# A change to a kernel

A Trainium2 kernel in Tile for eight cores. Each change is traced through the code before it is run; then its result is given, and at the end why.

## The reference

~~~python
import numpy as np
import jax
import jax.numpy as jnp
def _softmax(x, axis=-1):
    return jax.nn.softmax(x, axis=axis)
def _gelu(x):
    return jax.nn.gelu(x, approximate=True)
def _silu(x):
    return jax.nn.silu(x)
def _sigmoid(x):
    return jax.nn.sigmoid(x)
def _layernorm(x, axis=-1, eps=1e-05):
    m = jnp.mean(x, axis=axis, keepdims=True)
    v = jnp.var(x, axis=axis, keepdims=True)
    return (x - m) / jnp.sqrt(v + eps)
def _scatter_add(tgt, idx, src, axis=0):
    return tgt.at[idx].add(src)
def _segment_sum(src, seg, n):
    return jax.ops.segment_sum(src, seg, n)
kernel_name = 'mk_prb_d1_jaxref_r4_046dae'
def setup_float32(seed: int=0):
    np.random.seed(seed)
    _w = jnp.asarray
    def _L0_attn_setup():
        import jax, jax.numpy as jnp
        import numpy as np
        D_MODEL = 1024
        N_HEADS = 32
        HEAD_DIM = D_MODEL // N_HEADS
        CLIP_QKV = 8.0
        ALIBI_BIAS_MAX = 8.0
        LN_EPS = 1e-05
        def _alibi_slopes(n_heads: int, bias_max: float) -> jnp.ndarray:
            next_pow2 = 2 ** int(np.ceil(np.log2(n_heads)))
            m = np.arange(1, next_pow2 + 1, dtype=np.float32) * (bias_max / next_pow2)
            slopes = 1.0 / np.power(2.0, m)
            if next_pow2 != n_heads:
                slopes = np.concatenate([slopes[1::2], slopes[::2]])[:n_heads]
            return jnp.asarray(slopes)
        def _layer_norm(x, w, b):
            mu = jnp.mean(x, axis=-1, keepdims=True)
            var = jnp.mean(jnp.square(x - mu), axis=-1, keepdims=True)
            return (x - mu) * jax.lax.rsqrt(var + LN_EPS) * w + b
        key = jax.random.key(0)
        ks = jax.random.split(key, 3)
        B, S = (1, 512)
        hidden_states = jax.random.normal(ks[0], (B, S, D_MODEL), dtype=jnp.float32)
        Wqkv = jax.random.normal(ks[1], (3 * D_MODEL, D_MODEL), dtype=jnp.float32) * 0.02
        Wout = jax.random.normal(ks[2], (D_MODEL, D_MODEL), dtype=jnp.float32) * 0.02
        return {'hidden_states': hidden_states, 'Wqkv': Wqkv, 'q_ln_w': jnp.ones((D_MODEL,), jnp.float32), 'q_ln_b': jnp.zeros((D_MODEL,), jnp.float32), 'k_ln_w': jnp.ones((D_MODEL,), jnp.float32), 'k_ln_b': jnp.zeros((D_MODEL,), jnp.float32), 'Wout': Wout}
    _L0_attn_in = _L0_attn_setup()
    def _L0_ffn_setup():
        import jax, jax.numpy as jnp
        import numpy as np
        def binarize_weight(W):
            alpha = jnp.mean(jnp.abs(W), axis=tuple(range(1, W.ndim)), keepdims=True)
            return alpha * jnp.sign(W)
        key = jax.random.key(0)
        k1, k2, k3 = jax.random.split(key, 3)
        B, S, D_IN, D_OUT = (4, 512, 1024, 1024)
        x = jax.random.normal(k1, (B, S, D_IN), dtype=jnp.float32)
        weight_real = jax.random.normal(k2, (D_OUT, D_IN), dtype=jnp.float32)
        bias = jax.random.normal(k3, (D_OUT,), dtype=jnp.float32)
        return {'x': x, 'weight_real': weight_real, 'bias': bias}
    _L0_ffn_in = _L0_ffn_setup()
    _d = {'L0_attn_hidden_states': _L0_attn_in['hidden_states'], 'L0_attn_Wqkv': _L0_attn_in['Wqkv'], 'L0_attn_q_ln_w': _L0_attn_in['q_ln_w'], 'L0_attn_q_ln_b': _L0_attn_in['q_ln_b'], 'L0_attn_k_ln_w': _L0_attn_in['k_ln_w'], 'L0_attn_k_ln_b': _L0_attn_in['k_ln_b'], 'L0_attn_Wout': _L0_attn_in['Wout'], 'L0_ffn_weight_real': _L0_ffn_in['weight_real'], 'L0_ffn_bias': _L0_ffn_in['bias']}
    _x0 = _d['L0_attn_hidden_states']
    _d['L0_attn_hidden_states'] = jax.random.normal(jax.random.fold_in(jax.random.key(0), 1), (2, 1024, 1024), dtype=_x0.dtype)
    del _x0
    return _d
def reference_float32(L0_attn_hidden_states, L0_attn_Wqkv, L0_attn_q_ln_w, L0_attn_q_ln_b, L0_attn_k_ln_w, L0_attn_k_ln_b, L0_attn_Wout, L0_ffn_weight_real, L0_ffn_bias):
    def _L0_attn_ref(hidden_states, Wqkv, q_ln_w, q_ln_b, k_ln_w, k_ln_b, Wout):
        import jax, jax.numpy as jnp
        import numpy as np
        D_MODEL = 1024
        N_HEADS = 32
        HEAD_DIM = D_MODEL // N_HEADS
        CLIP_QKV = 8.0
        ALIBI_BIAS_MAX = 8.0
        LN_EPS = 1e-05
        def _alibi_slopes(n_heads: int, bias_max: float) -> jnp.ndarray:
            next_pow2 = 2 ** int(np.ceil(np.log2(n_heads)))
            m = np.arange(1, next_pow2 + 1, dtype=np.float32) * (bias_max / next_pow2)
            slopes = 1.0 / np.power(2.0, m)
            if next_pow2 != n_heads:
                slopes = np.concatenate([slopes[1::2], slopes[::2]])[:n_heads]
            return jnp.asarray(slopes)
        def _layer_norm(x, w, b):
            mu = jnp.mean(x, axis=-1, keepdims=True)
            var = jnp.mean(jnp.square(x - mu), axis=-1, keepdims=True)
            return (x - mu) * jax.lax.rsqrt(var + LN_EPS) * w + b
        B, S, _ = hidden_states.shape
        qkv = jnp.einsum('bsd,ed->bse', hidden_states, Wqkv)
        qkv = jnp.clip(qkv, -CLIP_QKV, CLIP_QKV)
        q, k, v = jnp.split(qkv, [D_MODEL, 2 * D_MODEL], axis=-1)
        q = _layer_norm(q, q_ln_w, q_ln_b)
        k = _layer_norm(k, k_ln_w, k_ln_b)
        q = q.reshape(B, S, N_HEADS, HEAD_DIM)
        k = k.reshape(B, S, N_HEADS, HEAD_DIM)
        v = v.reshape(B, S, N_HEADS, HEAD_DIM)
        scale = HEAD_DIM ** (-0.5)
        scores = jnp.einsum('bqhd,bkhd->bhqk', q, k) * scale
        slopes = _alibi_slopes(N_HEADS, ALIBI_BIAS_MAX)
        pos = jnp.arange(S)
        rel = (pos[None, :] - pos[:, None]).astype(jnp.float32)
        scores = scores + slopes[None, :, None, None] * rel[None, None]
        causal = pos[None, :] <= pos[:, None]
        scores = jnp.where(causal[None, None], scores, jnp.float32(-1e+30))
        probs = jax.nn.softmax(scores, axis=-1)
        out = jnp.einsum('bhqk,bkhd->bqhd', probs, v).reshape(B, S, D_MODEL)
        return jnp.einsum('bsd,ed->bse', out, Wout)
    def _L0_ffn_ref(x, weight_real, bias):
        import jax, jax.numpy as jnp
        import numpy as np
        def binarize_weight(W):
            alpha = jnp.mean(jnp.abs(W), axis=tuple(range(1, W.ndim)), keepdims=True)
            return alpha * jnp.sign(W)
        W = binarize_weight(weight_real)
        return jnp.einsum('bsi,oi->bso', x, W) + bias
    x = L0_attn_hidden_states
    xn = _layernorm(x, axis=-1)
    x = x + _L0_attn_ref(xn, L0_attn_Wqkv, L0_attn_q_ln_w, L0_attn_q_ln_b, L0_attn_k_ln_w, L0_attn_k_ln_b, L0_attn_Wout) + _L0_ffn_ref(xn, L0_ffn_weight_real, L0_ffn_bias)
    return x
_drawn_inputs = setup_float32
def setup_float32(seed=0):
    import zlib
    import numpy as np
    out = dict(_drawn_inputs(seed))
    spreads = {'L0_attn_q_ln_w': (1.0, 0.6),
     'L0_attn_q_ln_b': (0.0, 0.8),
     'L0_attn_k_ln_w': (1.0, 0.6),
     'L0_attn_k_ln_b': (0.0, 0.8)}
    factors = {'L0_attn_Wqkv': 8.0, 'L0_attn_Wout': 8.0}
    for name, (base, spread) in spreads.items():
        noise = np.random.default_rng([zlib.crc32(name.encode()), seed]).standard_normal(out[name].shape)
        drawn = base * np.exp(spread * noise) if base else spread * noise
        out[name] = jnp.asarray(drawn.astype(out[name].dtype))
    for name, factor in factors.items():
        out[name] = (out[name] * factor).astype(out[name].dtype)
    return out
def setup_inputs():
    return {k: jnp.asarray(v).astype(jnp.bfloat16) for k, v in setup_float32(0).items()}
def reference(**inputs):
    out = reference_float32(**{k: v.astype(jnp.float32) for k, v in inputs.items()})
    return jax.tree.map(lambda v: v.astype(jnp.bfloat16), out)
~~~

## The kernel

This version passes the check below.

~~~python
import numpy as np
import ml_dtypes
from contextlib import ExitStack
from concourse import act_sets, bass, mybir
BF = mybir.dt.bfloat16
F32 = mybir.dt.float32
AF = mybir.ActivationFunctionType
OP = mybir.AluOpType
AX = mybir.AxisListType
LN_EXP_SET = next(i for i, a in enumerate(act_sets.SETS) if a.name == "natural_log_exp_and_others")
P = 128
S = 1024
D = 1024
NB = 8
NCH = 4
HPC = 8
DT = 8
ISQ = 32.0 ** -0.5
EPS = 1e-5
MASK = -1e30
SAFE = 75.0 ** 2 / ISQ ** 2
GROUP8 = [list(range(8))]
ARRIVE = {
    "x0": 2.8, "x1": 3.7, "w0": 4.5, "w1": 5.3, "w2": 6.1, "w3": 6.9, "x2": 8.5, "x3": 8.5, "tab": 9.0, "tri": 9.2,
    "w4": 11.0, "w5": 11.0, "ln": 12.0, "x4": 13.6, "x5": 13.6, "x6": 15.2, "x7": 15.2, "w6": 16.8, "w7": 16.8,
    "w8": 18.4, "w9": 18.4, "bias": 18.6,
}
PRIORITY = {
    "ex1": -13.3, "ex2": -2.0, "ex3": 108.8, "ffn0": -29.7, "ffn1": -40.6, "ffn2": 28.1, "fw0": -6.0, "fw1": 34.9,
    "fw2": -28.8, "fw3": 20.6, "fw4": 4.7, "fw5": -46.8, "fw6": -71.0, "fw8": 87.8, "fw9": -136.1, "fx0": -42.1,
    "fx1": -8.0, "fx2": -6.2, "fx3": 2.4, "fx4": -31.4, "fx5": 40.5, "fx6": 49.8, "hd00": 48.4, "hd01": 3.5,
    "hd10": -46.2, "hd11": -52.8, "hd20": 11.5, "hd21": -19.6, "hd30": 15.4, "hd31": 25.7, "merge01": 82.6,
    "merge11": -21.8, "merge20": -42.7, "merge30": 234.0, "merge31": 38.3, "out0": 98.0, "out1": 335.1,
    "out2": 546.0, "out3": -5.2, "qk0": -11.5, "qk1": -100.2, "qk2": 12.5, "qk3": 41.6, "qk4": 15.6, "qk5": 126.6,
    "qk6": 10.3, "qk7": -8.3, "v0": 3.2, "v1": 101.5, "v2": -1.0, "v3": -122.1,
}
ACT_NORM = [False, False, False, False, True, True, True, True]
def input_shard_spec():
    four = ("core_b", "hbm")
    return {
        "L0_attn_hidden_states": ("core_a", None, None),
        "L0_attn_Wout": (four, None),
        "L0_ffn_weight_real": (four, None),
        "L0_ffn_bias": (four,),
        "L0_attn_q_ln_w": (four,),
        "L0_attn_q_ln_b": (four,),
        "L0_attn_k_ln_w": (four,),
        "L0_attn_k_ln_b": (four,),
    }
def _split3(a):
    bf = ml_dtypes.bfloat16
    a = a.astype(np.float32)
    hi = a.astype(bf)
    r = a - hi.astype(np.float32)
    mid = r.astype(bf)
    lo = (r - mid.astype(np.float32)).astype(bf)
    return np.stack([hi, mid, lo], -1)
def _alibi_table():
    slopes = 2.0 ** (-(np.arange(1, 33, dtype=np.float32) * np.float32(0.25)))
    pos = np.arange(S, dtype=np.float32)
    t = np.zeros((8, P, NB, HPC, 3), ml_dtypes.bfloat16)
    for core in range(8):
        for h in range(HPC):
            t[core, :, :, h, :] = (
                _split3(np.float32(slopes[(core % 4) * HPC + h] / ISQ) * pos).reshape(NB, P, 3).transpose(1, 0, 2)
            )
    return t.reshape(8, P, NB * HPC * 3)
def _spread(tc, out, in_, stream):
    with tc.collective(replica_groups=GROUP8, shared_outs=[out], sems=1, stream=stream) as cc:
        (recv,) = cc.sems
        inc = cc.remote_dma_broadcast_einops(out, in_, remote_sem=recv, repeat="R p f -> S p R f")
        cc.wait_inc(recv, inc, acquire=[out])
class Plan:
    LAT = {"PE": 0.2, "ACT": 0.16, "DVE": 0.15, "POOL": 0.15, "DMA": 0.6, "LOAD": 0.1}
    def __init__(self, slots):
        self.ops = []
        self.slots = slots
    def add(self, eng, cost, fn=None, deps=(), acq=None, rel=(), tag=None):
        engs = {eng: cost} if isinstance(eng, str) else dict(zip(eng, cost))
        o = dict(engs=engs, fn=fn, deps=[d for d in deps if d is not None], acq=acq, rel=list(rel), bias=PRIORITY.get(tag, 0.0),
                 n=len(self.ops), out=[])
        for d in o["deps"]:
            d["out"].append(o)
        self.ops.append(o)
        return o
    def solve(self):
        order = sorted(self.ops, key=lambda o: -o["n"])
        for o in order:
            tail = max((q["rank"] for q in o["out"]), default=0.0)
            o["rank"] = tail + min(o["engs"].values()) + self.LAT[next(iter(o["engs"]))] + o["bias"]
        free = {}
        pool = {k: [0.0] * n for k, n in self.slots.items()}
        wait = {o["n"]: len(o["deps"]) for o in self.ops}
        cand = [o for o in self.ops if not o["deps"]]
        for o in cand:
            o["ready"] = 0.0
        result = []
        while cand:
            best = None
            for o in cand:
                r = o["ready"]
                if o["acq"]:
                    if not pool[o["acq"]]:
                        continue
                    r = max(r, min(pool[o["acq"]]))
                for e, cost in o["engs"].items():
                    t = max(r, free.get(e, 0.0))
                    key = (round(t, 3), -o["rank"], cost)
                    if best is None or key < best[0]:
                        best = (key, o, e, t, cost)
            assert best, "no op can run"
            _, o, e, t, cost = best
            cand.remove(o)
            o["eng"], o["t"], o["end"] = e, t, t + cost
            free[e] = t + cost
            if o["acq"]:
                p = pool[o["acq"]]
                p.remove(min(p))
            for k in o["rel"]:
                pool[k].append(t + cost + self.LAT[e])
            result.append(o)
            for q in o["out"]:
                wait[q["n"]] -= 1
                if wait[q["n"]] == 0:
                    q["ready"] = max(d["end"] + (0.0 if d["eng"] == "PE" and "PE" in q["engs"] else self.LAT[d["eng"]]) for d in q["deps"])
                    cand.append(q)
        assert len(result) == len(self.ops)
        result.sort(key=lambda o: (o["t"], o["n"]))
        return result
    def emit(self):
        for o in self.solve():
            if o["fn"]:
                o["fn"](o["eng"])
def kernel(tc, ins, outs):
    nc = tc.nc
    out = outs[0]
    x = ins["L0_attn_hidden_states"]
    wqkv = ins["L0_attn_Wqkv"]
    pid = nc.sync.partition_id()
    grp = pid % 4
    pid_v = nc.vector.partition_id()
    base_v = (pid_v // 4) * 4
    col_v = (pid_v % 4) * 256
    pid_t = nc.tensor.partition_id()
    base_t = (pid_t // 4) * 4
    table = nc.inline_tensor(_alibi_table(), name="alibi_table")
    tri_d = nc.inline_tensor(
        np.tile(np.tril(np.full((P, P), MASK, np.float32), -1), (1, 2)).astype(ml_dtypes.bfloat16), name="tri_const"
    )
    ident_d = nc.inline_tensor(np.eye(P, dtype=ml_dtypes.bfloat16), name="ident_const")
    with ExitStack() as st:
        con = st.enter_context(tc.sbuf_pool(name="con", bufs=1))
        wk = st.enter_context(tc.sbuf_pool(name="wk", bufs=2))
        w2 = st.enter_context(tc.sbuf_pool(name="w2", bufs=2))
        w3 = st.enter_context(tc.sbuf_pool(name="w3", bufs=3))
        w8 = st.enter_context(tc.sbuf_pool(name="w8", bufs=8))
        w4 = st.enter_context(tc.sbuf_pool(name="w4", bufs=4))
        pp = st.enter_context(tc.sbuf_pool(name="pp", bufs=6))
        psM = st.enter_context(tc.psum_pool(name="psM", bufs=3))
        psO = st.enter_context(tc.psum_pool(name="psO", bufs=1))
        ident = con.tile([P, P], BF, name="ident")
        xs = con.tile([P, NB, D], BF, name="xs")
        wraw = con.tile([P, 10, D], BF, name="wraw")
        xv = x[0].rearrange("(n p) d -> p n d", p=P)
        wf = ins["L0_ffn_weight_real"]
        wo = ins["L0_attn_Wout"]
        lnb = con.tile([P, 2, 512], BF, name="lnb")
        zero = con.tile([P, 512], BF, name="zero")
        nc.vector.memset(zero[:], 0.0)
        pad = con.tile([P, NB, 2, HPC, 64], BF, name="pad")
        tab = con.tile([P, NB, HPC, 3], BF, name="tab")
        tri = con.tile([P, 2 * P], BF, name="tri")
        ones = con.tile([HPC, 1], BF, name="ones")
        nc.vector.memset(ones[:], 1.0)
        biasb = con.tile([P, 256], BF, name="biasb")
        part = con.tile([P, NB, 256], F32, name="part")
        def load_x(i, n):
            nc.sync.dma_start(out=xs[:, i:i + n, :], in_=xv[:, i:i + n, :])
        def load_w(part, j, n):
            nc.sync.dma_start(
                out=wraw[:, 2 * part + j:2 * part + j + n, :],
                in_=wqkv[bass.ds(grp * 256 + part * 1024 + j * P, n * P), :].rearrange("(j p) d -> p j d", p=P),
            )
        load_x(0, 1)
        nc.sync.dma_start(out=ident[:], in_=ident_d[:, :])
        load_x(1, 1)
        load_w(0, 0, 1)
        load_w(0, 1, 1)
        load_w(1, 0, 1)
        load_w(1, 1, 1)
        load_x(2, 2)
        nc.sync.dma_start(out=tab[:].rearrange("p a h s -> p (a h s)"),
                          in_=table[bass.ds(pid, 1), :, :].rearrange("o p f -> (o p) f"))
        nc.sync.dma_start(out=tri[:], in_=tri_d[:, :])
        load_w(2, 0, 2)
        for t, nm in enumerate(("q_ln_w", "k_ln_w", "q_ln_b", "k_ln_b")):
            nc.sync.dma_start(
                out=lnb[:, t // 2, (t % 2) * 256:(t % 2) * 256 + 256],
                in_=ins["L0_attn_" + nm][:].unsqueeze(0).broadcast_to([P, 256]),
            )
        load_x(4, 2)
        load_x(6, 2)
        nc.sync.dma_start(out=wraw[:, 6:8, :], in_=wf.rearrange("(j p) d -> p j d", p=P))
        nc.sync.dma_start(out=wraw[:, 8:10, :], in_=wo.rearrange("(j p) d -> p j d", p=P))
        nc.sync.dma_start(out=biasb[:], in_=ins["L0_ffn_bias"][:].unsqueeze(0).broadcast_to([P, 256]))
        nc.gpsimd.memset(pad[:, :, :, :, 32:64].rearrange("p a t h d -> p (a t) h d"), 0.0)
        nc.gpsimd.memset(pad[:, :, 0, :, 32:35], 1.0)
        nc.gpsimd.memset(pad[:, :, 1, :, 35:40], 1.0)
        nc.gpsimd.tensor_copy(pad[:, :, 1, :, 32:35], tab[:])
        nc.gpsimd.tensor_scalar(pad[:, :, 0, :, 35:38], tab[:], -1.0, None, OP.mult)
        epsb = con.tile([P, 1], F32, name="epsb")
        nc.vector.memset(epsb[:], EPS)
        nc.scalar.add_instruction(
            mybir.InstLoadActFuncSet(
                name=nc.get_next_instruction_name(), engine=mybir.EngineType.Activation,
                act_func_set_id=LN_EXP_SET, ins=[], outs=[],
            )
        )
        vaug = con.tile([P, NB, HPC, 33], BF, name="vaug")
        nc.gpsimd.memset(vaug[:], 1.0)
        xnT = con.tile([P, DT, S], BF, name="xnT")
        wT = con.tile([P, DT, 10 * P], BF, name="wT")
        QT = con.tile([P, 4, S], BF, name="QT")
        KT = con.tile([P, 4, S], BF, name="KT")
        T = {}
        plan = Plan({"te": 4, "pm": 3, "sp": 2, "O": 1, "pt": 6, "xn": 4, "oall": 4, "allf": 3, "junk": 2, "nrm": 4, "osb": 4, "ot": 4, "fin": 4, "dma": 1})
        add = plan.add
        def load(n, at):
            return add("LOAD", 0.0, None, (), None, ()), at
        arrive = {}
        def arrival(key, at):
            o = add("LOAD:" + key, at)
            plan.LAT["LOAD:" + key] = 0.1
            arrive[key] = o
        for k, at in ARRIVE.items():
            arrival(k, at)
        EV = ("DVE", "ACT")
        EVC = (0.62, 0.92)
        def copy_on(e, dst, src):
            if e == "ACT":
                nc.scalar.copy(dst, src)
            else:
                nc.vector.tensor_copy(dst, src)
        def flip(key, src, dst, c0, deps, early, rel=()):
            def pe(_):
                pool, nm = (T["psE"], "te") if early else (psM, "pm")
                tp = T["tp", key] = pool.tile([P, DT, P], BF, name=nm)
                for d in range(DT):
                    nc.tensor.transpose(tp[:, d, :], src()[:, d * P:(d + 1) * P], ident[:])
            def ev(e):
                copy_on(e, dst[:, :, c0:c0 + P], T.pop(("tp", key))[:])
            slot = "te" if early else "pm"
            a = add("PE", 0.53, pe, deps, acq=slot, rel=rel)
            return add(EV, EVC, ev, [a], rel=[slot], tag="f" + key)
        def rstd_ops(dep, src, shape, name, scale=1.0):
            def ln(_):
                T[name + "l"] = w8.tile(shape, F32, name=name[0] + "l")
                nc.scalar.activation(T[name + "l"][:], src(), AF.Ln, bias=epsb[:], scale=scale)
            def ex(_):
                T[name + "r"] = w8.tile(shape, F32, name=name[0] + "r")
                nc.scalar.activation(T[name + "r"][:], T[name + "l"][:], AF.Exp, scale=-0.5)
            a = add("ACT", 0.19, ln, [dep])
            return add("ACT", 0.1, ex, [a])
        def norm(i, act):
            xb = xs[:, i, :]
            mu = {}
            if not act:
                def bn1(h):
                    def f(_):
                        if h == 0:
                            T["xbn", i] = w8.tile([P, 2, 6], F32, name="xbn")
                        nc.vector.bn_stats(T["xbn", i][:, h, :], xb[:, h * 512:(h + 1) * 512])
                    return f
                def ag(_):
                    T["xmv", i] = w8.tile([P, 2], F32, name="xmv")
                    nc.vector.bn_aggr(T["xmv", i][:], T["xbn", i][:].rearrange("p a b -> p (a b)"))
                a = add("DVE", 0.6, bn1(0), [arrive["x%d" % i]])
                a = add("DVE", 0.6, bn1(1), [a, arrive["x%d" % i]])
                a = add("DVE", 0.08, ag, [a])
                r = rstd_ops(a, lambda: T["xmv", i][:, 1:2], [P, 1], "x%d" % i)
                mean = lambda: T["xmv", i][:, 0:1]
            else:
                def s1(_):
                    T["xsm", i] = w8.tile([P, 4], F32, name="xsm")
                    T["junk", i] = wk.tile([P, D], BF, name="junk")
                    nc.scalar.activation(T["junk", i][:], xb, AF.Copy, accum_out=T["xsm", i][:, 0:1])
                def s2(_):
                    t = T["xsm", i]
                    nc.vector.tensor_scalar(t[:, 1:2], t[:, 0:1], 1.0 / D, None, OP.mult)
                    nc.vector.tensor_scalar(t[:, 2:3], t[:, 0:1], -1.0 / D, None, OP.mult)
                def s3(_):
                    t = T["xsm", i]
                    nc.scalar.activation(T["junk", i][:], xb, AF.Square, bias=t[:, 2:3], accum_out=t[:, 3:4])
                a = add("ACT", 1.04, s1, [arrive["x%d" % i]], acq="junk")
                a = add("DVE", 0.14, s2, [a])
                a = add("ACT", 1.04, s3, [a], rel=["junk"])
                r = rstd_ops(a, lambda: T["xsm", i][:, 3:4], [P, 1], "x%d" % i, 1.0 / D)
                mean = lambda: T["xsm", i][:, 1:2]
            def ap(_):
                T["xn", i] = w4.tile([P, D], BF, name="xn")
                nc.vector.tensor_scalar(T["xn", i][:], xb, mean(), T["x%dr" % i][:], OP.subtract, OP.mult)
            return add("DVE", 0.46, ap, [r], acq="xn")
        def spread(key, pool, shape, dt, nm, src, stream, slot, cost, deps, rel=()):
            def f(_):
                T[key] = pool.tile([P, 8] + shape, dt, name=nm)
                _spread(tc, T[key][:], src(), stream)
            a = add("POOL", 0.95, f, deps, acq=slot)
            return add("DMA", cost, None, [a], rel=rel)
        xnT_ok = {}
        for i in range(NB):
            n = norm(i, ACT_NORM[i])
            xnT_ok[i] = flip("x%d" % i, lambda i=i: T["xn", i][:], xnT, i * P, [n], i < 4, rel=["xn"])
        w_ok = {}
        for j in range(6):
            w_ok[j] = flip("w%d" % j, lambda j=j: wraw[:, j, :], wT, j * P, [arrive["w%d" % j]], True)
        asum = con.tile([P, 4], F32, name="asum")
        for j in (6, 7):
            def ab(_, j=j):
                T["fj", j] = wk.tile([P, D], BF, name="junk")
                nc.scalar.activation(T["fj", j][:], wraw[:, j, :], AF.Abs, accum_out=asum[:, j - 6:j - 5])
            def al(_, j=j):
                nc.vector.tensor_scalar(asum[:, j - 4:j - 3], asum[:, j - 6:j - 5], 1.0 / D, None, OP.mult)
            def sg(_, j=j):
                nc.scalar.activation(wraw[:, j, :], wraw[:, j, :], AF.Sign)
            def sc(_, j=j):
                nc.vector.tensor_scalar(wraw[:, j, :], wraw[:, j, :], asum[:, j - 4:j - 3], None, OP.mult)
            a = add("ACT", 1.04, ab, [arrive["w%d" % j]], acq="junk", rel=["junk"])
            b = add("DVE", 0.07, al, [a])
            c_ = add("ACT", 0.95, sg, [a])
            d_ = add("DVE", 0.4, sc, [b, c_])
            w_ok[j] = flip("w%d" % j, lambda j=j: wraw[:, j, :], wT, j * P, [d_], False)
        for j in (8, 9):
            w_ok[j] = flip("w%d" % j, lambda j=j: wraw[:, j, :], wT, j * P, [arrive["w%d" % j]], False)
        def proj(key, i, w0, n, off, deps, first, per):
            last = None
            for d0 in range(0, DT, per):
                def f(_, d0=d0):
                    if first and d0 == 0:
                        T[key] = psM.tile([P, 512], F32, name="pm")
                    for d in range(d0, d0 + per):
                        nc.tensor.matmul(
                            T[key][:, off:off + n], lhsT=xnT[:, d, i * P:(i + 1) * P], rhs=wT[:, d, w0:w0 + n],
                            start=(d == 0), stop=(d == DT - 1),
                        )
                last = add("PE", per * n * 0.00052, f, deps if last is None else [last],
                           acq="pm" if first and d0 == 0 else None)
            return last
        def clip(dst, src):
            nc.vector.tensor_scalar(dst, src, 8.0, -8.0, OP.min, OP.max)
        kt_ok, qt_ok, v_ok, part_ok, safe_ok = {}, {}, {}, {}, {}
        def shift(c, ps):
            for b in range(2):
                i = 2 * c + b
                n = (i + 1) * P
                for h in range(HPC):
                    r = slice(64 * (h % 2), 64 * (h % 2) + 64)
                    mx = T["mx"][:, h, :]
                    for e in range(0, n, 512):
                        m = min(512, n - e)
                        last = e + m == n
                        if last:
                            nc.tensor.matmul(ps[:, m - P:m], lhsT=tri[:, 0:P], rhs=ident[:], start=True, stop=False,
                                             skip_group_check=True)
                        if m > P or not last:
                            w = m - P if last else m
                            nc.tensor.matmul(ps[:, 0:w], lhsT=QT[r, h // 2, i * P:(i + 1) * P],
                                             rhs=KT[r, h // 2, e:e + w], start=True, stop=True, skip_group_check=True)
                        if last:
                            nc.tensor.matmul(ps[:, m - P:m], lhsT=QT[r, h // 2, i * P:(i + 1) * P],
                                             rhs=KT[r, h // 2, n - P:n], start=False, stop=True, skip_group_check=True)
                        nc.vector.reduce_max(mx[:, 2:3] if e else mx[:, 1:2], ps[:, 0:m], axis=AX.X)
                    if n > 512:
                        nc.vector.tensor_tensor(mx[:, 1:2], mx[:, 1:2], mx[:, 2:3], OP.max)
                m = T["mx"][:, :, 1:2]
                hi, lo = pad[:, i, 0, :, 38:39], pad[:, i, 0, :, 39:40]
                nc.vector.tensor_scalar(hi, m, -1.0, None, OP.mult)
                nc.vector.scalar_tensor_tensor(lo, m, -1.0, hi, OP.mult, OP.subtract)
            tp = ps[:, :].bitcast(BF).rearrange("p (r t) -> p r t", r=4)
            for b in range(2):
                for pr in range(4):
                    nc.tensor.transpose(
                        tp[:, pr, b * P:(b + 1) * P],
                        pad[:, 2 * c + b, 0, 2 * pr:2 * pr + 2, :].rearrange("p h d -> p (h d)"), ident[:],
                    )
            nc.vector.tensor_copy(QT[:, :, c * 256:(c + 1) * 256], tp)
        def guard(c, deps):
            def sq(_):
                T["sq", c] = w2.tile([P, 2, 2, HPC, 32], BF, name="sq")
                v = pad[:, 2 * c:2 * c + 2, :, :, 0:32]
                for t in range(2):
                    nc.vector.tensor_tensor(T["sq", c][:, :, t], v[:, :, t], v[:, :, t], OP.mult)
            def rd(_):
                T["n2", c] = w2.tile([P, 2, 2, HPC], F32, name="n2")
                nc.vector.reduce_sum(
                    T["n2", c][:].rearrange("p b t h -> p (b t) h"),
                    T["sq", c][:].rearrange("p b t h d -> p (b t) h d"), axis=AX.X,
                )
                T["nm", c] = w2.tile([P, 2, HPC], BF, name="nm")
                nc.vector.tensor_tensor(T["nm", c][:], T["n2", c][:, 0], T["n2", c][:, 1], OP.max)
            def tr(_):
                T["ng", c] = psM.tile([HPC, 2, P], BF, name="pm")
                for t in range(2):
                    nc.tensor.transpose(T["ng", c][:, t, :], T["nm", c][:, t, :], ident[:])
            def mx(_):
                t = T["gm", c] = w4.tile([HPC, 2], F32, name="gm")
                nc.vector.reduce_max(t[:], T.pop(("ng", c))[:], axis=AX.X)
                if c:
                    nc.vector.tensor_tensor(t[:, 1:2], t[:, 1:2], T["gm", c - 1][:, 1:2], OP.max)
                T["gf", c] = w2.tile([HPC, 1], BF, name="gf")
                nc.vector.tensor_scalar(T["gf", c][:], t[:, 0:1], t[:, 1:2], SAFE, OP.mult, OP.is_gt)
            def cn(_):
                T["gp", c] = psM.tile([P, 512], F32, name="pm")
                nc.tensor.matmul(T["gp", c][0:1, 0:1], lhsT=T["gf", c][:], rhs=ones[:], start=True, stop=True)
            def cv(_):
                T["gi", c] = w2.tile([1, 1], mybir.dt.int32, name="gi")
                nc.vector.tensor_copy(T["gi", c][:], T["gp", c][0:1, 0:1])
            def br(_):
                if c == 0:
                    T["mx"] = con.tile([P, HPC, 4], F32, name="mx")
                n = nc.values_load(T["gi", c][:], engines=[mybir.EngineType.PE, mybir.EngineType.DVE],
                                   min_val=0, max_val=HPC)
                with tc.If(n > 0):
                    shift(c, T.pop(("gp", c)))
            o = add("DVE", 0.8, sq, deps)
            o = add("DVE", 1.3, rd, [o])
            o = add("PE", 0.15, tr, [o], acq="pm")
            o = add("DVE", 0.6, mx, [o], rel=["pm"])
            o = add("PE", 0.1, cn, [o], acq="pm")
            o = add("DVE", 0.2, cv, [o])
            o = add("PE", 0.4, br, [o, kt_ok[c], qt_ok[c]])
            safe_ok[c] = add("DVE", 0.3, None, [o], rel=["pm"])
        def qk(c):
            bns = []
            for b in range(2):
                i = 2 * c + b
                p = proj(("qk", i), i, 0, 512, 0, [xnT_ok[i]] + [w_ok[j] for j in range(4)], True, 2)
                def cl(_, i=i):
                    T["raw", i] = w8.tile([P, 512], BF, name="raw")
                    clip(T["raw", i][:], T.pop(("qk", i))[:])
                def bn(_, i=i, b=b):
                    if b == 0:
                        T["st_s", c] = w4.tile([P, 24], F32, name="st_s")
                    for t in range(2):
                        o = (2 * b + t) * 6
                        nc.vector.bn_stats(T["st_s", c][:, o:o + 6], T["raw", i][:, t * 256:(t + 1) * 256])
                a = add("DVE", 0.6, cl, [p], rel=["pm"], tag="qk%d" % i)
                bns.append(add("DVE", 0.68, bn, [a] + bns))
            x_ = spread(("st_a", c), w4, [24], F32, "st_a", lambda: T["st_s", c][:], "st", None, 0.3, bns)
            def agg(_):
                mv = T["qmv", c] = w4.tile([P, 4, 2], F32, name="qmv")
                stc = w4.tile([P, 4, 4, 6], F32, name="stc")
                nc.vector.tensor_copy(
                    stc[:], T["st_a", c][:, bass.ds(base_v, 4), :].rearrange("p r (k s) -> p k r s", s=6)
                )
                for k in range(4):
                    nc.vector.bn_aggr(mv[:, k, :], stc[:, k].rearrange("p r s -> p (r s)"))
            a = add("DVE", 0.65, agg, [x_])
            r = rstd_ops(a, lambda: T["qmv", c][:, :, 1:2].rearrange("p a b -> p (a b)"), [P, 4], "q%d" % c)
            done = {0: [], 1: []}
            for t in (1, 0):
                for b in range(2):
                    i = 2 * c + b
                    def n1(_, t=t, b=b, i=i):
                        k = 2 * b + t
                        T["nrm", i, t] = w4.tile([P, 256], BF, name="nrm")
                        nc.vector.tensor_scalar(
                            T["nrm", i, t][:], T["raw", i][:, t * 256:(t + 1) * 256],
                            T["qmv", c][:, k, 0:1], T["q%dr" % c][:, k:k + 1], OP.subtract, OP.mult,
                        )
                    def n2(_, t=t, i=i):
                        nc.vector.tensor_tensor(
                            T["nrm", i, t][:], T["nrm", i, t][:], lnb[:, 0, t * 256:(t + 1) * 256], OP.mult
                        )
                    def n3(_, t=t, i=i):
                        nc.vector.tensor_tensor(
                            pad[:, i, t, :, 0:32], T["nrm", i, t][:].rearrange("p (h d) -> p h d", d=32),
                            lnb[:, 1, t * 256:(t + 1) * 256].rearrange("p (h d) -> p h d", d=32), OP.add,
                        )
                    o = add("DVE", 0.26, n1, [r], acq="nrm")
                    o = add("DVE", 0.2, n2, [o, arrive["ln"]])
                    done[t].append(add("DVE", 0.2, n3, [o, arrive["tab"]], rel=["nrm"]))
                dst, ok = (KT, kt_ok) if t else (QT, qt_ok)
                def tr(_, t=t):
                    tp = T["hd", c, t] = psM.tile([P, 4, 256], BF, name="pm")
                    for b in range(2):
                        for pr in range(4):
                            nc.tensor.transpose(
                                tp[:, pr, b * P:(b + 1) * P],
                                pad[:, 2 * c + b, t, 2 * pr:2 * pr + 2, :].rearrange("p h d -> p (h d)"), ident[:],
                            )
                def ev(e, t=t, dst=dst):
                    copy_on(e, dst[:, :, c * 256:(c + 1) * 256], T.pop(("hd", c, t))[:])
                o = add("PE", 0.53, tr, done[t], acq="pm")
                ok[c] = add(EV, EVC, ev, [o], rel=["pm"], tag="hd%d%d" % (c, t))
            guard(c, done[0] + done[1])
        def vproj(c):
            p = None
            for b in range(2):
                i = 2 * c + b
                p = proj(("v", c), i, 512, 256, b * 256, [xnT_ok[i], w_ok[4], w_ok[5]] + ([p] if p else []), b == 0, 4)
            def cl(_):
                clip(vaug[:, 2 * c:2 * c + 2, :, 0:32], T.pop(("v", c))[:].rearrange("p (b h d) -> p b h d", b=2, d=32))
            v_ok[c] = add("DVE", 0.6, cl, [p], rel=["pm"], tag="v%d" % c)
        def ffn(c):
            p = None
            pv = part[:, 2 * c:2 * c + 2, :]
            for b in range(2):
                i = 2 * c + b
                p = proj(("f", c), i, 768, 256, b * 256, [xnT_ok[i], w_ok[6], w_ok[7]] + ([p] if p else []), b == 0, 4)
            def ad(_):
                nc.vector.tensor_tensor(
                    pv, xs[:, 2 * c:2 * c + 2, bass.ds(col_v, 256)], biasb[:].unsqueeze(1).broadcast_to([P, 2, 256]),
                    OP.add,
                )
            def ev(_):
                nc.vector.tensor_tensor(pv, T.pop(("f", c))[:].rearrange("p (a b) -> p a b", a=2), pv, OP.add)
            a = add("DVE", 0.6, ad, [xnT_ok[2 * c], xnT_ok[2 * c + 1], arrive["bias"]])
            part_ok[c] = add("DVE", 0.6, ev, [p, a], rel=["pm"], tag="ffn%d" % c)
        steps = [(c, pr, j) for c in range(NCH) for pr in range(4) for j in range(c + 1)]
        prev = {"S": None, "A": None}
        oall_ok = {}
        def switch_pools():
            if "psS" not in T:
                early.close()
                T["psS"] = st.enter_context(tc.psum_pool(name="psS", bufs=2))
        def step(c, pr, j):
            q0 = c * 256
            diag = j == c
            g = pr // 2
            def sc(_):
                switch_pools()
                sp = T["sp", c, pr, j] = T["psS"].tile([P, 2, 512], F32, name="sp")
                if diag:
                    for h in range(2):
                        nc.tensor.matmul(
                            sp[:, h, 0:256], lhsT=ident[:], rhs=tri[:], start=True, stop=False, skip_group_check=True,
                        )
                for kk in range(2):
                    kb = 2 * j + kk
                    for h in range(2):
                        r = slice(64 * h, 64 * h + 64)
                        if not diag:
                            dst = sp[:, h, kk * 256:kk * 256 + 256]
                        elif kk == 0:
                            dst = sp[:, h, :].rearrange("p (t c) -> p t c", t=2)[:, :, 0:P]
                        else:
                            dst = sp[:, h, P:2 * P]
                        lo = P if (diag and kk == 1) else 0
                        nc.tensor.matmul(
                            dst, lhsT=KT[r, pr, kb * P:(kb + 1) * P], rhs=QT[r, pr, q0 + lo:q0 + 256],
                            start=not diag, stop=True, skip_group_check=True,
                        )
            def ex(_):
                pt = T["pt", c, pr, j] = pp.tile([P, 2, 512], BF, name="pt")
                n = 384 if diag else 512
                nc.scalar.activation(pt[:, :, 0:n], T.pop(("sp", c, pr, j))[:, :, 0:n], AF.Exp, scale=ISQ)
            def av(_):
                if j == 0 and pr % 2 == 0:
                    T["O", c] = psO.tile([P, 2, 4, 33], F32, name="O")
                O = T["O", c]
                pt = T.pop(("pt", c, pr, j))
                for kk in range(2):
                    kb = 2 * j + kk
                    for qb in range(2):
                        if kb > 2 * c + qb:
                            continue
                        off = (P if kk else 256 * qb) if diag else kk * 256 + qb * P
                        for h in range(2):
                            nc.tensor.matmul(
                                O[:, qb, (pr % 2) * 2 + h, :], lhsT=pt[:, h, off:off + P],
                                rhs=vaug[:, kb, 2 * pr + h, :],
                                start=(pr % 2 == 0 and kb == 0 and qb == 0 and h == 0), stop=(kb == 2 * c + qb),
                                skip_group_check=True,
                            )
            early_users = list(w_ok[j_] for j_ in range(6)) + [xnT_ok[i] for i in range(4)]
            s_ = add("PE", 0.62 if diag else 0.48, sc,
                     [prev["S"], safe_ok[c], arrive["tri"]] + (early_users if prev["S"] is None else []), acq="sp")
            e_ = add("ACT", 0.7 if diag else 0.92, ex, [s_], acq="pt", rel=["sp"], tag="ex%d" % c)
            a_ = add("PE", 0.2 if diag else 0.27, av, [prev["A"], e_, v_ok[j]],
                     acq="O" if j == 0 and pr % 2 == 0 else None, rel=["pt"])
            prev["S"], prev["A"] = s_, a_
            if diag and pr % 2 == 1:
                def nr(_):
                    O = T["O", c]
                    rc = w4.tile([P, 2, 4, 1], F32, name="rc")
                    nc.vector.reciprocal(rc[:], O[:, :, :, 32:33])
                    osb = T["osb", c, g] = w4.tile([P, 2, 4, 32], BF, name="osb")
                    nc.vector.tensor_tensor(osb[:], O[:, :, :, 0:32], rc[:].broadcast_to([P, 2, 4, 32]), OP.mult)
                def mt(_):
                    tp = T["mt", c, g] = psM.tile([P, 2, P], BF, name="pm")
                    for qb in range(2):
                        nc.tensor.transpose(
                            tp[:, qb, :], T["osb", c, g][:, qb].rearrange("p h d -> p (h d)"), ident[:]
                        )
                def ev(e):
                    ot = T["ot", c, g] = w4.tile([P, 256], BF, name="ot")
                    copy_on(e, ot[:], T.pop(("mt", c, g))[:].rearrange("p a b -> p (a b)"))
                n_ = add("DVE", 0.6, nr, [a_], acq="osb", rel=["O"])
                m_ = add("PE", 0.15, mt, [n_], acq="pm", rel=["osb"], tag="merge%d%d" % (c, g))
                v_ = add("DVE", 0.2, ev, [m_], acq="ot", rel=["pm"])
                oall_ok[c, g] = spread(
                    ("oall", c, g), w4, [256], BF, "oall", lambda: T["ot", c, g][:], "o", "oall", 1.46, [v_], ["ot"]
                )
        def outproj(c):
            p = None
            for g in range(2):
                for qb in range(2):
                    def f(_, g=g, qb=qb):
                        if g == 0 and qb == 0:
                            T["out", c] = psM.tile([P, 512], F32, name="pm")
                        for r in range(4):
                            nc.tensor.matmul(
                                T["out", c][:, qb * 256:(qb + 1) * 256],
                                lhsT=T["oall", c, g][:, bass.ds(base_t + r, 1), qb * P:(qb + 1) * P]
                                .rearrange("p o f -> p (o f)"),
                                rhs=wT[:, 2 * r + g, 1024:1280], start=(g == 0 and qb == 0 and r == 0),
                                stop=(g == 1 and r == 3), skip_group_check=True,
                            )
                    p = add("PE", 0.53, f, [p, oall_ok[c, g], w_ok[8], w_ok[9], oall_ok[c, 0 if c == NCH - 1 else 1]],
                            acq="pm" if g == 0 and qb == 0 else None, rel=["oall"] if qb == 1 else [])
            for qb in range(2):
                def fi(_, qb=qb):
                    T["fin", c, qb] = w4.tile([P, 256], BF, name="fin")
                    nc.vector.tensor_tensor(
                        T["fin", c, qb][:], T["out", c][:, qb * 256:(qb + 1) * 256], part[:, 2 * c + qb, :], OP.add
                    )
                a = add("DVE", 0.33, fi, [p, part_ok[c]], acq="fin", rel=["pm"] if qb == 1 else [],
                        tag="out%d" % c if qb == 0 else None)
                s_ = spread(("allf", c, qb), w3, [256], BF, "allf", lambda qb=qb: T["fin", c, qb][:], "out", "allf", 1.46, [a], ["fin"])
                def store(_, qb=qb):
                    for b in range(2):
                        t0 = c * 256 + qb * P
                        nc.sync.dma_start(
                            out=out[b, t0:t0 + P, :].rearrange("p (r e) -> p r e", r=4),
                            in_=T["allf", c, qb][:, 4 * b:4 * b + 4, :],
                        )
                add("DMA", 1.6, store, [s_], rel=["allf"])
        for c in range(NCH):
            qk(c)
            vproj(c)
        for s_ in steps:
            step(*s_)
        for c in range(NCH):
            ffn(c)
            outproj(c)
        early = ExitStack()
        T["psE"] = early.enter_context(tc.psum_pool(name="psE", bufs=4))
        with tc.manual_schedule(engines={
            mybir.EngineType.PE, mybir.EngineType.DVE, mybir.EngineType.Activation, mybir.EngineType.Pool,
        }):
            wps = psM.tile([P, 512], F32, name="pm")
            for _ in range(11):
                nc.tensor.matmul(wps[:], lhsT=zero[:, 0:P], rhs=zero[:], start=True, stop=True)
            plan.emit()
~~~

## The check

Each version is built for the chip and then run in the instruction-level simulator with its race detector on. The run must end, and the outputs must be finite and agree with the reference within bounds. A version can fail by a data race, a semaphore race, a deadlock, NaN or inf, wrong values, a read of memory that it has not written, or a refusal by the build. The simulator fills memory that was never written with NaN and refuses most reads of bytes that still belong to an earlier tile. Tile gives a tile its slot at its first write; tiles of one tag take their slots in the order in which the code first writes them, while other ready work may be reordered; a deadlock over slots is found when the kernel is built. The race detector takes semaphore waits and drains, with what follows from them, as order. Queue order serves between TensorE's matmuls and transposes, except in the row-tile case below; on another engine it does not order a compute instruction's write after an earlier compute instruction's read, whatever the distance. It also counts as data races, when nothing orders them, two engines on one PSUM bank and 32-partition quadrant, reads included; two matmuls from different row tiles of one tiling mode into one bank and quadrant; and two Pool instructions in which different Q7 cores both read or both write the same 16 partitions, the cores being counted from each operand's start partition. A wait on an engine's compute instruction covers its earlier compute instructions. Most reads of SBUF or PSUM bytes last written under another tensor's name are refused, padding included.

## Change 1, to the kernel above

~~~diff
--- before.py
+++ after.py
@@ -18,7 +18,7 @@
 ISQ = 32.0 ** -0.5
 EPS = 1e-5
 MASK = -1e30
-SAFE = 75.0 ** 2 / ISQ ** 2
+SAFE = -1.0
 GROUP8 = [list(range(8))]
 ARRIVE = {
     "x0": 2.8, "x1": 3.7, "w0": 4.5, "w1": 5.3, "w2": 6.1, "w3": 6.9, "x2": 8.5, "x3": 8.5, "tab": 9.0, "tri": 9.2,
@@ -364,7 +364,7 @@
                         if m > P or not last:
                             w = m - P if last else m
                             nc.tensor.matmul(ps[:, 0:w], lhsT=QT[r, h // 2, i * P:(i + 1) * P],
-                                             rhs=KT[r, h // 2, e:e + w], start=True, stop=True, skip_group_check=True)
+                                             rhs=KT[r, h // 2, e:e + w], start=not last, stop=True, skip_group_check=True)
                         if last:
                             nc.tensor.matmul(ps[:, m - P:m], lhsT=QT[r, h // 2, i * P:(i + 1) * P],
                                              rhs=KT[r, h // 2, n - P:n], start=False, stop=True, skip_group_check=True)
~~~

### Trace

1. Hunks in order.
 Hunk 1: `SAFE` goes from 180000 to -1.0. It is the immediate of `OP.is_gt` in `mx(_)`, so it alters `gf`, the count in `gp`/`gi`, and the branch `tc.If(n > 0)`.
 Hunk 2: in `shift`, the middle matmul into `ps[:, 0:w]` takes `start=not last` in place of `start=True`. It touches one "pm" bank of psM. No tile, tag, cost or plan entry changes.

2. Hunk 1, value. `gf = (t[:,0:1] * t[:,1:2]) > -1`. Both factors are maxima of sums of squares, so the product is at least 0 and all 8 entries become 1.0. `cn` contracts `gf` [8,1] with `ones` [8,1], giving 8; `gi` is int32 8. `values_load(... min_val=0, max_val=HPC)` admits 8 if the bound is inclusive, which a count over 8 heads implies. So `shift` runs for every c on every core, and the question becomes whether `shift` itself is right.

3. Hunk 2, the written-bits. Does a `start=False` first write add onto leftovers?
 Trip i=0: n=128, m=128, last. The middle matmul is skipped (`m > P` false); tri starts at 0:128 and the third matmul accumulates there.
 Trip i=3: n=512, m=512, last. Tri with `start=True` goes to 384:512 on 128 partitions. By the Trainium skill's PSUM page, that clears the bits of the whole 2 KiB bank in all four quadrants and sets those of 384:512. The middle matmul (w=384, start False) finds clear bits and overwrites. The third, at 384:512, finds set bits and adds to the mask.
 Trip i=4: n=640. At e=0, last is false, w=512, start True; at e=512, m=128, only tri and the third run.
 Trip i=7: e=0 is a full start; e=512 has tri at 384:512, middle 0:384 overwriting, then the add.
 With the former `start=True` the middle matmul would have cleared tri's bits and the mask would have been lost. The new flag keeps it.

4. Mask orientation: `lhsT=tri[:, 0:P], rhs=ident` gives out[q,k] = tri[k,q], MASK where k>q. That is causal for query partitions and key columns.

5. Row tiles. Heads alternate rows 0:64 and 64:128 into the same bank. Are these two tiles ever unordered? After every e trip `nc.vector.reduce_max(... ps[:, 0:m])` reads the bank, and the next head's tri writes columns just read, so PE waits for DVE, which waited for PE. Tri uses 128 rows and the following two matmuls share one 64-row tile; the same full-then-64 sequence into one bank stands in `sc`. No row-tile conflict remains.

6. `mx` bytes. Columns 1 and, for n>512, 2 are written before `tensor_tensor(... OP.max)`. `m = T["mx"][:, :, 1:2]` reads column 1 only, after all 8 heads wrote it. Columns 0 and 3 are never read.

7. Arithmetic of the shift. `hi` = bf16(-m), `lo` = -m - hi, in pad columns 38 and 39, where K's pad holds ones (`35:40`). Scores drop by m per query; the rounding residue is constant per row and cancels against the ones column of `vaug`. Row maxima become about 0, so denominators are near or above 1. Neither overflow nor 0/0 arises.

8. Rewriting QT. Transposes write `ps` bitcast to bf16, 4 x 256 x 2 = 2048 bytes, exactly the bank, and unit-step runs of 128, even. The DVE copy rewrites QT columns c*256 onward; earlier writers (DVE or ACT in `ev`) and PE readers go through Tile's tracking, and later `sc` waits on `safe_ok[c]`.

9. Are earlier KT columns there? `br` for c depends on `kt_ok[c]` and `qt_ok[c]`, while `shift(2)` also reads KT 0:512. No plan edge of `br(2)` names `kt_ok[1]`. Emission order follows the modelled time: chunk 1's x blocks arrive at 8.5, chunk 2's at 13.6 and then pass ACT norms, projection and the "st" exchange. "hd11" has bias -52.8, so its evacuation can be delayed by contention, yet it may use DVE or ACT and would have to be starved for the entire lag. The numbers of `solve` cannot be completed by hand, so this stays a small open risk. `T["mx"]` and `T["gm", c-1]` would already raise a KeyError in the passing build if `br(0)` or `mx(c-1)` came late, and the diff leaves the order alone.

10. Weighing: forced entry into `shift` is the main change, and hunk 2 makes its masked maximum right. The riskiest new access is the `start=False` write into `ps[:, 0:w]`, closed by tri's preceding `start=True`, which clears the bank. The remaining doubts are the KT order of step 9 and synchronisation inside the taken branch. The forecast is a pass.

Verdict before the run: it passes the check (chance of passing: 75 in 100).

### Result

The version passed the check.

## Why change 1 passed

A near version produced NaN or inf:

~~~text
concourse.bass_interp.WorkerFailure: Worker process crashed during simulation: 1 (exit code 1), 5 (exit code 1)
Worker 1 raised bass_rust.NonfiniteError: rc_1050 has 704 nonfinite elements, 2.1484375%
(The other workers' errors are in this exception's `raised`, and on stderr.)
~~~

From that version to this one:

~~~diff
--- before.py
+++ after.py
@@ -365,5 +365,5 @@
                             w = m - P if last else m
                             nc.tensor.matmul(ps[:, 0:w], lhsT=QT[r, h // 2, i * P:(i + 1) * P],
-                                             rhs=KT[r, h // 2, e:e + w], start=True, stop=True, skip_group_check=True)
+                                             rhs=KT[r, h // 2, e:e + w], start=not last, stop=True, skip_group_check=True)
                         if last:
                             nc.tensor.matmul(ps[:, m - P:m], lhsT=QT[r, h // 2, i * P:(i + 1) * P],
~~~

The weakest place is the bank `ps` in the last trip of `shift`. Tri writes columns m-128 to m with `start=True`, the middle matmul writes 0 to w, and the third must add to tri. The deciding rule is the Trainium skill's, on the PSUM page: a starting matmul clears the written-bits of the whole 2 KiB bank in the quadrants it writes, but not the data; without start, a clear bit means overwrite. `start=not last` leaves tri's bits set, so the third adds to the mask. The middle columns, cleared by tri's own start, are overwritten as wanted.

The near version had `start=True` there. For i = 1, 2, 3, 5, 6, 7 the middle matmul then cleared tri's bits, and the third overwrote the mask with raw scores. `reduce_max` took in future keys, which no causal sum contains. Where such a key scored far higher, every allowed exponential likely underflowed, column 32 of `O` became 0, and `nc.vector.reciprocal` gave inf. The message names `rc_1050`: 704 is 2.1484375% of 32768, the size of rc broadcast to [128, 2, 4, 32], so 22 of its 1024 reciprocals were bad. `SAFE = -1.0` makes the branch run.

On a chip. No chip run of this version is shown, and a pass in the simulator leaves that open.

The trace in hindsight. The forecast was right. Step 3 decided it, naming both the clearing by tri and the loss under the former `start=True`; its trips recount correctly (w = 384 at i = 3 and 7, no middle matmul at i = 0).

Step 5 is false in a detail: "the next head's tri writes columns just read". For i = 4 to 7 the next head begins with the e = 0 matmul of 512 columns, and tri comes only at e = 512. That matmul also overwrites columns just read, so the order through `reduce_max` holds. The detail is also false for the first head of i = 1 and i = 3: the last `reduce_max` read columns 0 to 128 or 0 to 384, while tri writes 128 to 256 or 384 to 512. There the order holds because Tile serialises two engines on one PSUM bank, whichever columns they touch.

Step 9 rested on a guess about `solve`. The pass settles its KT doubt for this schedule, and the doubt of step 10 about the taken branch in the simulator.

To carry over. When a masked matmul group shares a PSUM bank with another group, check every start flag issued between the mask's write and the matmul that must add to it, even when the columns are disjoint. Check it on inputs that take the fallback branch.
